# A change to a kernel

A Trainium2 kernel in raw Bass. Each change is traced through the code before it is run; then its result is given, and at the end why.

## The inputs

From the reference program:

~~~python
kernel_name = 'mk_decoder_postln_d1_seqx_r8_07e46f'
~~~

The reference program's inputs, by name, type and shape:

~~~text
x: float32 [4, 256, 256]
ctx_1024: float32 [4, 256, 128]
L0_attn_w_qkv: float32 [6144, 256]
L0_attn_w_o: float32 [256, 2048]
L0_xattn_Wq: float32 [128, 128]
L0_xattn_bq: float32 [128]
L0_xattn_Wk: float32 [128, 128]
L0_xattn_bk: float32 [128]
L0_ffn_weight: float32 [256, 256]
L0_ffn_gate_w: float32 [8, 256]
L0_ffn_A_w: float32 [8, 16, 256]
L0_ffn_B_w: float32 [8, 256, 16]
~~~

## The kernel

This version passes the check below. Parts that the changes do not touch are left out, as marked.

~~~python
from contextlib import ExitStack
import concourse.bass as bass
from concourse import mybir
F32 = mybir.dt.float32
F32R = mybir.dt.float32r
ALU = mybir.AluOpType
ACT = mybir.ActivationFunctionType
AX = mybir.AxisListType
P = 128
BATCH, SEQ, DM = 4, 256, 256
HEADS, HD, WINDOW = 16, 128, 64
CTX = 128
EXPERTS, RANK = 8, 16
LORA_ALPHA = 16.0
EPS = 1e-5
SCALE = float(HD) ** -0.5
TOK = BATCH * SEQ
KT = DM // P
TILES = TOK // P
GROUPS = HEADS // 2
SLOTS = 4
HALVES = BATCH // 2
PASS = GROUPS * 2 // SLOTS
UNITS = HALVES * PASS * SLOTS
LAST_IT = HALVES * PASS - 1
PAIR = 2 * SEQ
S0 = SEQ // 2
S1 = SEQ - WINDOW
SW = S0 + S1
FW = DM + EXPERTS + EXPERTS * RANK
PIECE = 512
QK_H0, QK_H1, WV, WO = range(4)
WARM_UP = 13
LOADED = 16
def build(nc, x_nat, x_T, ctx_T, w_qk, w_v, w_o, cross_wT, ffn_T, lora_bT,
          rope_cos, rope_sin, score_mask, identity, below, out):
    ctx = ExitStack()
    with ctx:
        def sb(name, shape, dt=F32):
            return ctx.enter_context(nc.sbuf_tensor(name, shape, dt))
        def bank(name):
            return ctx.enter_context(nc.psum_tensor(name, [P, 512], F32))
        def sem(name):
            return ctx.enter_context(nc.semaphore(name))
        x_hi = sb("x_hi", [P, KT, TOK], F32R)
        x_lo = sb("x_lo", [P, KT, TOK], F32R)
        acc = sb("acc", [P, TILES, DM])
        stage = sb("stage", [P, 4, PIECE])
        ff_sb = sb("ff_sb", [P, 2, 2, FW])
        lora = sb("lora", [P, 2, 2, PAIR // 2])
        qk_hi = sb("qk_hi", [P, 2, 2, KT, HD], F32R)
        qk_lo = sb("qk_lo", [P, 2, 2, KT, HD], F32R)
        v_hi = sb("v_hi", [P, KT, HEADS * HD], F32R)
        v_lo = sb("v_lo", [P, KT, HEADS * HD], F32R)
# ... lines 55 to 66 left out
        mix_T = sb("mix_T", [P, BATCH, 2, SEQ])
        cosT = sb("cosT", [P, PAIR])
        sinT = sb("sinT", [P, PAIR])
        mask = sb("mask", [P, SW])
        ident = sb("ident", [P, P])
        cross_w = sb("cross_w", [P, 2 * CTX + 2])
        xq_w, xk_w, xbias = cross_w[:, 0:CTX], cross_w[:, CTX:2 * CTX], cross_w[:, 2 * CTX:]
        ffn_w = sb("ffn_w", [P, KT, FW])
        lora_b = sb("lora_b", [P, DM])
        tri = sb("tri", [P, EXPERTS * EXPERTS])
        nmin = sb("nmin", [P, 2, 2])
        carrier = sb("carrier", [1, 2 * SLOTS])
        rsum = sb("rsum", [P, 2, 2])
        rinv = sb("rinv", [P, 2, 2])
        xmax = sb("xmax", [P, BATCH, 2])
        xsum = sb("xsum", [P, BATCH, 2])
        xinv = sb("xinv", [P, BATCH, 2])
        stats = sb("stats", [P, TILES, 6])
        moments = sb("moments", [P, 3, TILES, 2])
        veps = sb("veps", [P, 3, TILES])
        rstd = sb("rstd", [P, 3, TILES])
        power = sb("power", [P, 2])
        nlmax = sb("nlmax", [P, TILES])
        lexp = sb("lexp", [P, TILES, EXPERTS])
        before = sb("before", [P, TILES, EXPERTS, 2, EXPERTS])
        rank = sb("rank", [P, TILES * EXPERTS])
        chosen = sb("chosen", [P, TILES, EXPERTS])
        gsum = sb("gsum", [P, TILES])
        ginv = sb("ginv", [P, TILES])
        x_first = rope[:, 0:2, :]
        x_second = energy[:, 0:2, :, :].rearrange("p a b n -> p a (b n)")
        ctx_sb = kr[:, :, :].rearrange("p a n -> p (a n)")
        flat_vals = vals[:, :, :, :, :].rearrange("p a b c n -> p (a b c n)")
        xq_sb, xk_sb = flat_vals[:, 0:TOK], flat_vals[:, TOK:2 * TOK]
        def x1_T(part):
            i, n = part
            return energy[:, i // 2 % 2, :, i % 2 * P:(i % 2 + n) * P]
        def x2_T(part):
            i, n = part
            return energy[:, 2 + i // 2 % 2, :, i % 2 * P:(i % 2 + n) * P]
        def ff(part):
            i, n = part
            return ff_sb[:, i // 2 % 2, i % 2:i % 2 + n, :]
        def lora_t(part):
            i, n = part
            return lora[:, 0, i // 2 % 2, i % 2 * P:(i % 2 + n) * P].rearrange("p (m n) -> p m n", n=P)
        def lora_tT(part):
            i, n = part
            return lora[:, 1, i // 2 % 2, i % 2 * P:(i % 2 + n) * P]
        def rows(part):
            i, n = part
            return acc[:, i:i + n, :]
        def residual_in_bank(part):
            return part[0] >= 4
        def end(part):
            return part[0] + part[1]
# ... lines 123 to 127 left out
        last_banks_T = [bank_t[0], bank_t[1], bank_t[0], bank_t[1]]
        bank_y = dict(zip(range(4, TILES), last_banks))
        bank_x1T = {0: bank_t[1], 2: bank_t[1]} | dict(zip(range(4, TILES), last_banks_T))
        bank_xm = {0: bank_q, 2: bank_q} | bank_y
        bank_x2T = {0: bank_t[0], 2: bank_k} | dict(zip(range(4, TILES), last_banks_T))
        bank_ff = {0: bank_s, 2: [bank_q, bank_k]} | {i: [bank_x2T[i]] for i in range(4, TILES)}
        bank_lT = {0: bank_t[0], 2: bank_k} | dict(zip(range(4, TILES), last_banks_T))
        bank_f = {0: bank_q, 2: bank_q} | bank_y
        ctx_in = [sem(f"ctx_in{i}") for i in range(2)]
        xT_in, tab_in, ffn_in = (sem(n) for n in ("xT_in", "tab_in", "ffn_in"))
        piece_in = [sem(f"piece_in{i}") for i in range(4)]
        hi_done = [sem(f"hi_done{i}") for i in range(4)]
        lo_done = [sem(f"lo_done{i}") for i in range(4)]
        xhi_done, x_split = sem("xhi_done"), sem("x_split")
        xT2_in = sem("xT2_in")
        zeroed = sem("zeroed")
        xproj_ready, xproj_copied = sem("xproj_ready"), sem("xproj_copied")
        energy_ready, xmax_done, xexp_done, xinv_done, energy_done = (
            sem(n) for n in ("energy_ready", "xmax_done", "xexp_done", "xinv_done", "energy_done"))
        mix_ready, mix_copied = sem("mix_ready"), sem("mix_copied")
        q_ready, k_ready, v_ready, v_copied = (sem(n) for n in ("q_ready", "k_ready", "v_ready", "v_copied"))
        q_scaled, k_scaled, q_rotated, k_rotated = (
            sem(n) for n in ("q_scaled", "k_scaled", "q_rotated", "k_rotated"))
        scores_ready, masked_done, exp_done, rinv_done, probs_done = (
            sem(n) for n in ("scores_ready", "masked_done", "exp_done", "rinv_done", "probs_done"))
        t_ready, t_copied, o_ready = sem("t_ready"), sem("t_copied"), sem("o_ready")
        head_hi_done, head_done = sem("head_hi_done"), sem("head_done")
        last_y_ready = sem("last_y_ready")
        y_ready, y_added = sem("y_ready"), sem("y_added")
        ln_moments = [sem(f"ln_moments{i}") for i in range(3)]
        ln_stats, ln_veps = sem("ln_stats"), sem("ln_veps")
        ln_rstd = [sem(f"ln_rstd{i}") for i in range(3)]
        x1_done, x1T_ready, x1T_copied = sem("x1_done"), sem("x1T_ready"), sem("x1T_copied")
        xm_ready, x2_summed, x2_done, x2T_ready, x2T_copied = (
            sem(n) for n in ("xm_ready", "x2_summed", "x2_done", "x2T_ready", "x2T_copied"))
        ff_ready, ff_copied, base_done, lmax_done, lexp_done, gate_step, lora_done = (
            sem(n) for n in ("ff_ready", "ff_copied", "base_done", "lmax_done", "lexp_done", "gate_step",
                             "lora_done"))
        lT_ready, lT_copied, f_ready, x3_summed, x3_done = (
            sem(n) for n in ("lT_ready", "lT_copied", "f_ready", "x3_summed", "x3_done"))
        out_done = sem("out_done")
        loop_half = [0]
        def back(it, slot, n):
            turns, slot = divmod(slot - n, SLOTS)
            return (it + turns if turns else it), slot
        def present(it, slot, n):
            return not isinstance(it, int) or 0 <= SLOTS * it + slot - n < UNITS
        def first(it):
            return isinstance(it, int) and it == 0
        def half_of(it):
            return it // PASS if isinstance(it, int) else loop_half[0]
        def group_of(it, slot):
            return it * 2 + (slot // 2 - GROUPS * half_of(it))
        def wait(eng, semaphore, it, slot, each, plus):
            value = it * (each * SLOTS) + (each * slot + plus)
            if not isinstance(value, int) or value > 0:
                eng.wait_ge(semaphore, value)
        def wait_piece(eng, semaphore, it, slot, each=1):
            eng.wait_ge(semaphore, it * (2 * each) + each * (slot // 2 + 1))
        def all_steps(eng, step):
            for slot in range(SLOTS):
                step(0, slot)
            loop_half[0] = 0
            with eng.Fori(1, PASS) as it:
                for slot in range(SLOTS):
                    step(it, slot)
            for slot in range(SLOTS):
                step(PASS, slot)
            loop_half[0] = 1
            with eng.Fori(PASS + 1, 2 * PASS - 1) as it:
                for slot in range(SLOTS):
                    step(it, slot)
            for slot in range(SLOTS):
                step(LAST_IT, slot)
        B0, B1 = (0, 2), (2, 2)
        T4, T5, T6, T7 = ((i, 1) for i in range(4, TILES))
        def first_of_second_half(it, slot):
            return isinstance(it, int) and it == PASS and slot == 0
        def last(it, slot, n):
            return isinstance(it, int) and it == LAST_IT and slot == n
        def staged(piece):
            if piece == WV:
                return stage[:, piece, :].rearrange("p (k n) -> p k n", k=KT)
            return stage[:, piece, :]
        def weight_part(piece, it, slot, part):
            if piece == WV:
                return (v_hi, v_lo)[part][:, :, bass.ds(group_of(it, slot) * (2 * HD), 2 * HD)]
            if piece == WO:
                return (o_hi, o_lo)[part][:, bass.ds(group_of(it, slot) * (2 * DM), 2 * DM)]
            return (qk_hi, qk_lo)[part][:, piece, :, :, :].rearrange("p a k n -> p (a k n)")
        block = ctx.enter_context(nc.Block())
        @block.sync
        def _(sp):
            def load(piece, n, g):
                src = (w_qk[g, :, 0:PIECE], w_qk[g, :, PIECE:2 * PIECE], w_v[g, :, :], w_o[g, :, :])[piece]
                if not isinstance(n, int) or n:
                    sp.wait_ge(lo_done[piece], n)
                sp.dma_start(stage[:, piece, :], src).then_inc(piece_in[piece], 16)
            sp.dma_start(ctx_sb[:, 0:PAIR], ctx_T[:, 0:PAIR]).then_inc(ctx_in[0], 16)
            sp.dma_start(cross_w[:, :], cross_wT).then_inc(ctx_in[0], 16)
            sp.dma_start(ctx_sb[:, PAIR:2 * PAIR], ctx_T[:, PAIR:2 * PAIR]).then_inc(ctx_in[1], 16)
            sp.dma_start(x_first, x_T[:, :, 0:PAIR]).then_inc(xT_in, 16)
            load(QK_H0, 0, 0)
            sp.dma_start(cosT[:, :], rope_cos).then_inc(tab_in, 16)
            sp.dma_start(sinT[:, :], rope_sin).then_inc(tab_in, 16)
            load(QK_H1, 0, 0)
            load(WV, 0, 0)
            sp.dma_start(mask[:, :], score_mask).then_inc(tab_in, 16)
            sp.dma_start(ident[:, :], identity).then_inc(tab_in, 16)
            load(WO, 0, 0)
            sp.dma_start(acc[:, :, :], x_nat).then_inc(y_added, LOADED)
            sp.dma_start(ffn_w[:, :, :], ffn_T).then_inc(ffn_in, 16)
            sp.dma_start(lora_b[:, :], lora_bT).then_inc(ffn_in, 16)
            sp.dma_start(tri[:, :], below).then_inc(ffn_in, 16)
            load(QK_H0, 1, 1)
            load(QK_H1, 1, 1)
            load(WV, 1, 1)
            sp.wait_ge(mix_ready, BATCH)
            sp.dma_start(x_second, x_T[:, :, PAIR:2 * PAIR]).then_inc(xT2_in, 16)
            load(QK_H0, 2, 2)
            load(WO, 1, 1)
            with sp.Fori(2, GROUPS - 1) as n:
                load(QK_H1, n, n)
                load(WV, n, n)
                load(QK_H0, n + 1, n + 1)
                load(WO, n, n)
            load(QK_H1, GROUPS - 1, GROUPS - 1)
            load(WV, GROUPS - 1, GROUPS - 1)
            load(QK_H0, GROUPS, 0)
            load(WO, GROUPS - 1, GROUPS - 1)
            with sp.Fori(0, GROUPS - 1) as g:
                load(QK_H1, g + GROUPS, g)
                load(QK_H0, g + (GROUPS + 1), g + 1)
            load(QK_H1, 2 * GROUPS - 1, GROUPS - 1)
            for part in (B0, B1, T4, T5, T6, T7):
                sp.wait_ge(x3_done, end(part))
                sp.dma_start(out[:, part[0]:end(part), :], rows(part)).then_inc(out_done, 16)
            sp.wait_ge(out_done, 16 * 6)
        @block.tensor
        def _(pe):
            def three_passes(dst, w, x, first, last):
                for n, (a, b) in enumerate(((0, 0), (0, 1), (1, 0))):
                    mm = pe.matmul(dst, w[a], x[b], start=first and n == 0, stop=last and n == 2)
                return mm
            def project(dst, what, it, slot):
                pair, j = half_of(it), slot % 2
                for k in range(KT):
                    mm = three_passes(dst[:, :], (qk_hi[:, j, what, k, :], qk_lo[:, j, what, k, :]),
                                      (x_hi[:, k, pair * PAIR:(pair + 1) * PAIR],
                                       x_lo[:, k, pair * PAIR:(pair + 1) * PAIR]), k == 0, k == KT - 1)
                return mm
            def q_project(it, slot):
                wait_piece(pe, lo_done[slot % 2], it, slot)
                wait(pe, q_scaled, it, slot, 1, 0)
                project(bank_q, 0, it, slot).then_inc(q_ready, 1)
            def k_project(it, slot):
                wait(pe, k_scaled, it, slot, 1, 0)
                project(bank_k, 1, it, slot).then_inc(k_ready, 1)
            def v_project(it, slot):
                if half_of(it) == 0:
                    wait_piece(pe, lo_done[WV], it, slot)
                if first(it):
                    wait(pe, v_copied, it, slot, 1, 0)
                else:
                    wait(pe, y_added, it, slot, 1, LOADED - 3)
                for m in range(2):
# ... lines 294 to 300 left out
            def scores(it, slot):
                wait(pe, q_rotated, it, slot, 1, 1)
                wait(pe, k_rotated, it, slot, 1, 1)
                q, k = qr[:, slot % 2, :], kr[:, slot % 2, :]
                for b in range(2):
                    wait(pe, masked_done, it, slot, 2, b - 1)
                    o = b * SEQ
                    pe.matmul(bank_s[b][:, 0:S0], q[:, o:o + P], k[:, o:o + P], start=True, stop=True)
                    pe.matmul(bank_s[b][:, S0:SW], q[:, o + P:o + SEQ], k[:, o + WINDOW:o + SEQ],
                              start=True, stop=True).then_inc(scores_ready, 1)
            def transposes(it, slot):
                for b in range(2):
                    wait(pe, probs_done, it, slot, 2, b + 1)
                    wait(pe, t_copied, it, slot, 2, b - 1)
                    t, p = bank_t[b], probs[:, b, :]
                    pe.transpose(t[:, 0:P], p[:, 0:P], ident[:, :])
                    pe.transpose(t[:, P:P + WINDOW], p[0:WINDOW, P:2 * P], ident[0:WINDOW, 0:WINDOW])
                    pe.transpose(t[:, P + WINDOW:SW], p[:, 2 * P:3 * P], ident[:, :]).then_inc(t_ready, 1)
# ... lines 319 to 330 left out
            def add_residual(part, bank, stop):
                return pe.matmul(bank[:, 0:DM], ident[:, :], acc[:, part[0], :], start=False, stop=stop)
            def last_out_project(part):
                i = part[0]
                pe.wait_ge(head_done, UNITS)
                c = (i - 4) * P
                for j in range(2):
                    o = ((GROUPS - 1) * 2 + j) * DM
                    mm = three_passes(bank_y[i][:, 0:DM],
                                      (head_hi[:, 2 + j, c:c + P], head_lo[:, 2 + j, c:c + P]),
                                      [w[:, o:o + DM] for w in (o_hi, o_lo)], j == 0, False)
                pe.wait_ge(y_added, LOADED + UNITS - 5 + i // 2)
                add_residual(part, bank_y[i], True).then_inc(last_y_ready, 1)
            def out_project(it, slot):
                pair, b = divmod(slot, 2)
# ... lines 346 to 348 left out
                if present(it, slot, -3):
                    wait(pe, v_copied, *back(it, slot, -3), 1, 1)
                else:
                    wait(pe, y_added, it, slot, 1, LOADED)
                for m in range(2):
# ... lines 354 to 360 left out
            def step(it, slot):
                if last(it, slot, 2):
                    pe.wait_ge(x2_summed, end(B0))
                if first_of_second_half(it, slot):
                    pe.wait_ge(x_split, 2)
                q_project(it, slot)
                k_project(it, slot)
                if last(it, slot, 1):
                    x1_transposes(B0)
                if last(it, slot, 3):
                    x1_transposes(B1)
                    lora_transposes(B0)
                if last(it, slot, 2):
                    x2_transposes(B0)
                if first(it) and slot == 0:
                    cross_energy()
# ... lines 377 to 380 left out
                if last(it, slot, 2):
                    pe.wait_ge(masked_done, 2 * (UNITS - 3))
                    feed_forward(B0)
                if last(it, slot, 1):
                    pe.wait_ge(x1T_copied, end(B0))
                if last(it, slot, 3):
                    pe.wait_ge(x1T_copied, end(B1))
                    pe.wait_ge(lT_copied, end(B0))
                if present(it, slot, 2):
                    transposes(*back(it, slot, 2))
                if first(it) and slot == 1:
                    pe.wait_ge(mix_copied, BATCH)
                if last(it, slot, 1):
                    pe.wait_ge(q_scaled, UNITS - 2)
                    cross_mix(B0)
                if last(it, slot, 2):
                    pe.wait_ge(ff_copied, end(B0))
                if last(it, slot, 3):
                    pe.wait_ge(q_scaled, UNITS)
                    lora_add(B0)
                if present(it, slot, 1):
                    scores(*back(it, slot, 1))
# ... lines 403 to 406 left out
            def cross_project():
                for n in range(4):
                    pe.wait_ge(ctx_in[n // 2], (32, 16)[n // 2])
                    w, o = (xq_w, xk_w)[n % 2], (n // 2) * PAIR
                    pe.matmul(proj_bank[n][:, :], w[:, :], ctx_sb[:, o:o + PAIR],
                              start=True, stop=True).then_inc(xproj_ready, 1)
            def cross_energy():
                pe.wait_ge(xproj_copied, 4)
                for b in range(BATCH):
                    for m in range(2):
                        o = b * SEQ
                        mm = pe.matmul(proj_bank[b][:, m * SEQ:(m + 1) * SEQ],
                                       xq_sb[:, o + m * P:o + (m + 1) * P], xk_sb[:, o:o + SEQ],
                                       start=True, stop=True)
                    mm.then_inc(energy_ready, 1)
            def cross_transposes():
                pe.wait_ge(tab_in, 64)
                for b in range(BATCH):
                    pe.wait_ge(energy_done, b + 1)
                    for k in range(2):
                        for m in range(2):
                            c = k * SEQ + m * P
                            mm = pe.transpose(proj_bank[b][:, c:c + P], energy[:, b, m, k * P:(k + 1) * P],
                                              ident[:, :])
                    mm.then_inc(mix_ready, 1)
            def transpose_part(part, dst):
                i, n = part
                for k in range(KT):
                    for m in range(n):
                        c = (k * n + m) * P
                        mm = pe.transpose(dst[:, c:c + P], acc[:, i + m, k * P:(k + 1) * P], ident[:, :])
                return mm
            def x1_transposes(part):
                pe.wait_ge(x1_done, end(part))
                transpose_part(part, bank_x1T[part[0]]).then_inc(x1T_ready, part[1])
            def cross_mix(part):
# ... lines 443 to 452 left out
            def x2_transposes(part):
                pe.wait_ge(x2_done, end(part))
                transpose_part(part, bank_x2T[part[0]]).then_inc(x2T_ready, part[1])
# ... lines 456 to 465 left out
            def last_gates(part):
                pe.wait_ge(x2T_copied, end(part))
                for k in range(KT):
                    mm = pe.matmul(bank_x2T[part[0]][:, DM:FW], x2_T(part)[:, k, :], ffn_w[:, k, DM:FW],
                                   start=(k == 0), stop=(k == KT - 1))
                mm.then_inc(ff_ready, 1)
            def last_dense(part):
                for k in range(KT):
                    pe.matmul(bank_f[part[0]][:, 0:DM], x2_T(part)[:, k, :], ffn_w[:, k, 0:DM],
                              start=(k == 0), stop=False)
                add_residual(part, bank_f[part[0]], False)
            def lora_transposes(part):
                i, n = part
                pe.wait_ge(lora_done, end(part))
                for m in range(n):
                    mm = pe.transpose(bank_lT[i][:, m * P:(m + 1) * P], lora_t(part)[:, m, :], ident[:, :])
                mm.then_inc(lT_ready, n)
            def lora_add(part):
                i, n = part
                pe.wait_ge(lT_copied, end(part))
                for m in range(n):
                    mm = pe.matmul(bank_f[i][:, m * DM:(m + 1) * DM], lora_tT(part)[:, m * P:(m + 1) * P],
                                   lora_b[:, :], start=not residual_in_bank(part), stop=True)
                mm.then_inc(f_ready, n)
# ... lines 490 to 497 left out
            transposes(LAST_IT, 2)
            pe.wait_ge(x3_summed, end(B0))
            cross_mix(B1)
            v_project(LAST_IT, 3)
# ... lines 502 to 529 left out
            last_gates(T5)
            pe.wait_ge(ff_copied, end(T4))
            x2_transposes(T6)
            last_dense(T5)
            pe.wait_ge(ff_copied, end(T5))
            x2_transposes(T7)
            last_gates(T6)
            last_dense(T6)
            pe.wait_ge(ff_copied, end(T6))
            lora_transposes(T4)
            last_gates(T7)
            lora_add(T4)
            last_dense(T7)
            pe.wait_ge(ff_copied, end(T7))
            lora_transposes(T5)
            lora_add(T5)
# ... lines 546 to 550 left out
        def _(dve):
            def q_scale(it, slot):
                rotate(it, slot, q_ready, q_rotated, bank_q, 0).then_inc(q_scaled, 1)
            def k_scale(it, slot):
                rotate(it, slot, k_ready, k_rotated, bank_k, 2).then_inc(k_scaled, 1)
            def rotate(it, slot, ready, rotated, src, n):
                wait(dve, ready, it, slot, 1, 1)
                wait(dve, rotated, it, slot, 1, 0)
                h = HD // 2
                dve.tensor_tensor(rope[:, n, :], src[:, :], cosT[:, :], ALU.mult)
                dve.tensor_tensor(rope[0:h, n + 1, :], src[h:HD, :], sinT[h:HD, :], ALU.mult)
                return dve.tensor_tensor(rope[h:HD, n + 1, :], src[0:h, :], sinT[0:h, :], ALU.mult)
            def mask_and_max(it, slot):
                for b in range(2):
                    wait(dve, scores_ready, it, slot, 2, b + 1)
                    wait(dve, exp_done, it, slot, 2, b - 1)
                    dve.memset(carrier[0:1, 2 * slot + b:2 * slot + b + 1], 0.0)
                    for t, (a, z) in enumerate(((0, S0), (S0, SW))):
                        last = dve.tensor_tensor_reduce(masked[:, b, a:z], bank_s[b][:, a:z], mask[:, a:z],
                                                        -SCALE, 3e38, ALU.add, ALU.min, nmin[:, b, t:t + 1])
                    last.then_inc(masked_done, 1)
            def normalise(it, slot):
                for b in range(2):
                    wait(dve, exp_done, it, slot, 2, b + 1)
                    dve.reciprocal(rinv[:, b, :], rsum[:, b, :]).then_inc(rinv_done, 1)
                    wait(dve, rinv_done, it, slot, 2, b + 1)
                    dve.tensor_scalar(probs[:, b, 0:S0], probs[:, b, 0:S0], rinv[:, b, 0:1], None, ALU.mult)
                    dve.tensor_scalar(probs[:, b, P + WINDOW:], probs[:, b, P + WINDOW:], rinv[:, b, 1:2],
                                      None, ALU.mult).then_inc(probs_done, 1)
            def head_low(it, slot):
                wait(dve, head_hi_done, it, slot, 1, 1)
                dve.tensor_tensor(head_lo[:, slot, :], bank_o[:, :], head_hi[:, slot, :].bitcast(F32),
                                  ALU.subtract).then_inc(head_done, 1)
            def add_output(it, slot):
                wait(dve, y_ready, it, slot, 1, 1)
                wait(dve, y_added, it, slot, 1, LOADED)
                sums = rows((4 * half_of(it) + 2 * (slot % 2), 2)).rearrange("p m n -> p (m n)")
                dve.tensor_tensor(sums, bank_vy[:, :], sums, ALU.add).then_inc(y_added, 1)
            def cross_max(b):
                dve.wait_ge(energy_ready, b + 1)
                dve.tensor_reduce(xmax[:, b, :], proj_bank[b][:, :].rearrange("p (m n) -> p m n", m=2),
                                  AX.X, ALU.max, negate=True).then_inc(xmax_done, 1)
            def cross_normalise(b):
                dve.wait_ge(xexp_done, b + 1)
                dve.reciprocal(xinv[:, b, :], xsum[:, b, :]).then_inc(xinv_done, 1)
                dve.wait_ge(xinv_done, b + 1)
                for m in range(2):
                    last = dve.tensor_scalar(energy[:, b, m, :], energy[:, b, m, :], xinv[:, b, m:m + 1],
                                             None, ALU.mult)
                last.then_inc(energy_done, 1)
            def split_x_first():
                dve.wait_ge(xT_in, 16)
                dve.tensor_copy(x_hi[:, :, 0:PAIR], x_first).then_inc(xhi_done, 1)
                dve.wait_ge(xhi_done, 1)
                dve.tensor_tensor(x_lo[:, :, 0:PAIR], x_first, x_hi[:, :, 0:PAIR].bitcast(F32),
                                  ALU.subtract).then_inc(x_split, 1)
            def step(it, slot):
# ... lines 608 to 616 left out
                if last(it, slot, 0):
                    norm_sums(0, B0)
                    norm_sums(0, B1)
                if last(it, slot, 1):
                    ln2_sums(B0)
                if last(it, slot, 2):
                    gating(B0)
                if last(it, slot, 3):
                    ln3_sums(B0)
                if present(it, slot, 1):
                    normalise(*back(it, slot, 1))
                if last(it, slot, 0):
                    norm_apply(0, B0, x1_done)
                if last(it, slot, 1):
                    norm_apply(1, B0, x2_done)
                if present(it, slot, 4):
                    add_output(*back(it, slot, 4))
                if present(it, slot, 2):
                    head_low(*back(it, slot, 2))
                if last(it, slot, 1):
                    norm_apply(0, B1, x1_done)
                if last(it, slot, 3):
                    norm_apply(2, B0, x3_done)
            counted = 0
            def summed(part, m):
                return bank_y[m][:, 0:DM] if residual_in_bank(part) else acc[:, m, :]
            def norm_sums(norm, part):
                nonlocal counted
                i, n = part
                for m in range(i, i + n):
                    dve.bn_stats(stats[:, m, :], summed(part, m)).then_inc(ln_stats, 1)
                counted += n
                dve.wait_ge(ln_stats, counted)
                for m in range(i, i + n):
                    last = dve.bn_aggr(moments[:, norm, m, :], stats[:, m, :])
                last.then_inc(ln_moments[norm], n)
            def norm_apply(norm, part, done):
                dve.wait_ge(ln_rstd[norm], end(part))
                for m in range(part[0], end(part)):
                    dve.tensor_scalar(acc[:, m, :], summed(part, m), moments[:, norm, m, 0:1],
                                      rstd[:, norm, m:m + 1], ALU.subtract, ALU.mult).then_inc(done, 1)
            def last_sums(norm, part, ready, value):
                dve.wait_ge(ready, value)
                norm_sums(norm, part)
            def ln2_sums(part):
                i, n = part
                dve.wait_ge(x1_done, end(part))
                dve.wait_ge(xm_ready, end(part))
                dve.tensor_tensor(rows(part), bank_xm[i][:, 0:n * DM].rearrange("p (m n) -> p m n", m=n),
                                  rows(part), ALU.add).then_inc(x2_summed, n)
                dve.wait_ge(x2_summed, end(part))
                norm_sums(1, part)
            gates = 0
            def counted_gate(instruction):
                nonlocal gates
                gates += 1
                instruction.then_inc(gate_step, 1)
                return gates
            def gating(part):
                (i, n), e8, z = part, EXPERTS, end(part)
                f = ff(part)
                logit = f[:, :, DM:DM + e8]
                dve.wait_ge(ff_copied, z)
                dve.tensor_reduce(nlmax[:, i:z], logit, AX.X, ALU.max, negate=True).then_inc(lmax_done, n)
                for t in range(i, z):
                    other = logit[:, t - i, :].unsqueeze(1).to_broadcast([P, e8, e8])
                    mine = logit[:, t - i, :].unsqueeze(2).to_broadcast([P, e8, e8])
                    larger, equal = before[:, t, :, 0, :], before[:, t, :, 1, :]
                    compared = counted_gate(dve.tensor_tensor(equal, other, mine, ALU.is_equal))
                    dve.tensor_tensor(larger, other, mine, ALU.is_gt)
                    dve.wait_ge(gate_step, compared)
                    made = counted_gate(dve.tensor_tensor(
                        equal, equal, tri[:, :].rearrange("p (e f) -> p e f", f=e8), ALU.mult))
                dve.wait_ge(gate_step, made)
                made = counted_gate(dve.tensor_reduce(
                    rank[:, i * e8:z * e8], before[:, i:z, :, :, :].rearrange("p m e t f -> p (m e) (t f)"),
                    AX.X, ALU.add))
                dve.wait_ge(lexp_done, z)
                dve.wait_ge(gate_step, made)
                for t in range(i, z):
                    made = counted_gate(dve.scalar_tensor_tensor(
                        chosen[:, t, :], rank[:, t * e8:(t + 1) * e8], 1.5, lexp[:, t, :], ALU.is_lt, ALU.mult,
                        accum_out=gsum[:, t:t + 1]))
                dve.wait_ge(gate_step, made)
                made = counted_gate(dve.reciprocal(ginv[:, i:z], gsum[:, i:z]))
                dve.wait_ge(gate_step, made)
                for t in range(i, z):
                    dve.scalar_tensor_tensor(lora_t(part)[:, t - i, :].rearrange("p (e r) -> p e r", e=e8),
                                             f[:, t - i, DM + e8:FW].rearrange("p (e r) -> p e r", e=e8),
                                             ginv[:, t:t + 1],
                                             chosen[:, t, :].unsqueeze(2).to_broadcast([P, e8, RANK]),
                                             ALU.mult, ALU.mult).then_inc(lora_done, 1)
            def ln3_sums(part):
                i, n = part
                dve.wait_ge(base_done, end(part))
                dve.wait_ge(f_ready, end(part))
                dve.tensor_tensor(rows(part), bank_f[i][:, 0:n * DM].rearrange("p (m n) -> p m n", m=n),
                                  rows(part), ALU.add).then_inc(x3_summed, n)
                dve.wait_ge(x3_summed, end(part))
                norm_sums(2, part)
            for b in range(2):
                dve.memset(probs[:, b, P:P + WINDOW], 0.0).then_inc(zeroed, 1)
            dve.memset(power[:, :], -0.5).then_inc(zeroed, 1)
            split_x_first()
            dve.wait_ge(x_split, 1)
            dve.wait_ge(tab_in, 64)
            all_steps(dve, step)
            mask_and_max(LAST_IT, 3)
            normalise(LAST_IT, 3)
            ln2_sums(B1)
            head_low(LAST_IT, 2)
            norm_apply(1, B1, x2_done)
            add_output(LAST_IT, 0)
            head_low(LAST_IT, 3)
            add_output(LAST_IT, 1)
            last_sums(0, T4, last_y_ready, 1)
            last_sums(0, T5, last_y_ready, 2)
            norm_apply(0, T4, x1_done)
            last_sums(0, T6, last_y_ready, 3)
            norm_apply(0, T5, x1_done)
            last_sums(0, T7, last_y_ready, 4)
            norm_apply(0, T6, x1_done)
            norm_apply(0, T7, x1_done)
            last_sums(1, T4, xm_ready, end(T4))
            gating(B1)
            norm_apply(1, T4, x2_done)
            last_sums(1, T5, xm_ready, end(T5))
            last_sums(1, T6, xm_ready, end(T6))
            norm_apply(1, T5, x2_done)
            last_sums(1, T7, xm_ready, end(T7))
            norm_apply(1, T6, x2_done)
            norm_apply(1, T7, x2_done)
            gating(T4)
            ln3_sums(B1)
            gating(T5)
            norm_apply(2, B1, x3_done)
            last_sums(2, T4, f_ready, end(T4))
            gating(T6)
            norm_apply(2, T4, x3_done)
            last_sums(2, T5, f_ready, end(T5))
            gating(T7)
            norm_apply(2, T5, x3_done)
            last_sums(2, T6, f_ready, end(T6))
            last_sums(2, T7, f_ready, end(T7))
            norm_apply(2, T6, x3_done)
            norm_apply(2, T7, x3_done)
        @block.scalar
        def _(act):
            def weight_high(piece, it, slot):
                wait_piece(act, piece_in[piece], it, slot, 16)
                if piece in (QK_H0, QK_H1):
                    wait(act, k_ready, it, slot, 1, -1)
                act.activation(weight_part(piece, it, slot, 0), staged(piece), ACT.Copy).then_inc(hi_done[piece], 1)
            def copy_probs(it, slot):
                for b in range(2):
                    wait(act, t_ready, it, slot, 2, b + 1)
                    wait(act, o_ready, it, slot, 2, b - 1)
                    act.activation(probs_T[:, b, :], bank_t[b][:, 0:SW], ACT.Copy).then_inc(t_copied, 1)
            def head_high(it, slot):
                wait(act, o_ready, it, slot, 2, 2)
                if not first(it):
                    wait(act, y_added, it, 2 * (slot // 2), 1, LOADED - 2)
                act.activation(head_hi[:, slot, :], bank_o[:, :], ACT.Copy).then_inc(head_hi_done, 1)
            def exps(it, slot):
                for b in range(2):
                    wait(act, masked_done, it, slot, 2, b + 1)
                    wait(act, t_ready, it, slot, 2, b - 1)
                    act.activation(probs[:, b, 0:S0], masked[:, b, 0:S0], ACT.Exp, bias=nmin[:, b, 0:1],
                                   scale=-1.0, accum_out=rsum[:, b, 0:1])
                    act.activation(probs[:, b, P + WINDOW:], masked[:, b, S0:SW], ACT.Exp, bias=nmin[:, b, 1:2],
                                   scale=-1.0, accum_out=rsum[:, b, 1:2]).then_inc(exp_done, 1)
            def copy_values(it, slot):
                pair, b = divmod(slot, 2)
                wait(act, v_ready, it, slot, 1, 1)
                wait(act, o_ready, it, 2 * pair, 2, -4)
                act.activation(vals[:, pair, b, :, :].rearrange("p m n -> p (m n)"), bank_vy[:, :],
                               ACT.Copy).then_inc(v_copied, 1)
            def step(it, slot):
# ... lines 795 to 799 left out
                if last(it, slot, 1):
                    copy_x1T(B0)
                if last(it, slot, 3):
                    copy_x1T(B1)
                    copy_loraT(B0)
                if last(it, slot, 2):
                    copy_x2T(B0)
                if first(it) and slot == 2:
                    act.wait_ge(xT2_in, 16)
# ... lines 809 to 815 left out
                if last(it, slot, 2):
                    copy_ff(B0)
                if present(it, slot, 2):
                    copy_probs(*back(it, slot, 2))
                if present(it, slot, 1):
                    exps(*back(it, slot, 1))
                if last(it, slot, 2):
                    gate_exps(B0)
                if present(it, slot, 2):
                    head_high(*back(it, slot, 2))
            def cross_exps():
                for b in range(BATCH):
                    act.wait_ge(xmax_done, b + 1)
                    for m in range(2):
                        last = act.activation(energy[:, b, m, :], proj_bank[b][:, m * SEQ:(m + 1) * SEQ], ACT.Exp,
                                              bias=xmax[:, b, m:m + 1], accum_out=xsum[:, b, m:m + 1])
                    last.then_inc(xexp_done, 1)
            def copy_mix():
                for b in range(BATCH):
                    act.wait_ge(mix_ready, b + 1)
                    act.activation(mix_T[:, b, :, :].rearrange("p k n -> p (k n)"), proj_bank[b][:, :],
                                   ACT.Copy).then_inc(mix_copied, 1)
            def add_bias(n):
                act.wait_ge(xproj_ready, n + 1)
                act.wait_ge(ctx_in[0], 32)
                dst, o = (xq_sb, xk_sb)[n % 2], (n // 2) * PAIR
                act.activation(dst[:, o:o + PAIR], proj_bank[n][:, :], ACT.Identity,
                               bias=xbias[:, n % 2:n % 2 + 1]).then_inc(xproj_copied, 1)
            def copy_T(src, dst, part, copied):
                n = part[1] * P
                act.activation(dst, src[:, 0:KT * n].rearrange("p (k n) -> p k n", k=KT),
                               ACT.Copy).then_inc(copied, part[1])
            def copy_x1T(part):
                act.wait_ge(x1T_ready, end(part))
                copy_T(bank_x1T[part[0]], x1_T(part), part, x1T_copied)
            def copy_x2T(part):
                act.wait_ge(x2T_ready, end(part))
                copy_T(bank_x2T[part[0]], x2_T(part), part, x2T_copied)
            def copy_ff(part):
                o = DM if residual_in_bank(part) else 0
                for m in range(part[1]):
                    act.wait_ge(ff_ready, part[0] + m + 1)
                    act.activation(ff(part)[:, m, o:FW], bank_ff[part[0]][m][:, o:FW],
                                   ACT.Copy).then_inc(ff_copied, 1)
            def gate_exps(part):
                act.wait_ge(lmax_done, end(part))
                for m in range(part[1]):
                    i = part[0] + m
                    act.activation(lexp[:, i, :], ff(part)[:, m, DM:DM + EXPERTS], ACT.Exp,
                                   bias=nlmax[:, i:i + 1]).then_inc(lexp_done, 1)
            def copy_loraT(part):
                act.wait_ge(lT_ready, end(part))
                act.activation(lora_tT(part), bank_lT[part[0]][:, 0:part[1] * P],
                               ACT.Copy, scale=LORA_ALPHA).then_inc(lT_copied, part[1])
            add_bias(0)
            weight_high(QK_H0, 0, 0)
            for n in (1, 2, 3):
                add_bias(n)
            act.wait_ge(zeroed, 3)
            all_steps(act, step)
            copy_probs(LAST_IT, 2)
            exps(LAST_IT, 3)
            copy_values(LAST_IT, 3)
            head_high(LAST_IT, 2)
            copy_probs(LAST_IT, 3)
            head_high(LAST_IT, 3)
            copy_x2T(B1)
            copy_x1T(T4)
            copy_x1T(T5)
            copy_ff(B1)
            copy_x1T(T6)
            copy_x1T(T7)
            gate_exps(B1)
            copy_loraT(B1)
            copy_x2T(T4)
            copy_x2T(T5)
            copy_ff(T4)
            copy_ff(T5)
            copy_x2T(T6)
            gate_exps(T4)
            copy_x2T(T7)
            copy_ff(T6)
            copy_loraT(T4)
            gate_exps(T5)
            copy_ff(T7)
            copy_loraT(T5)
            gate_exps(T6)
            copy_loraT(T6)
            gate_exps(T7)
            copy_loraT(T7)
        @block.gpsimd
        def _(pool):
            def weight_low(piece, it, slot):
                wait_piece(pool, hi_done[piece], it, slot)
                pool.tensor_tensor(weight_part(piece, it, slot, 1), staged(piece),
                                   weight_part(piece, it, slot, 0).bitcast(F32),
                                   ALU.subtract).then_inc(lo_done[piece], 1)
            def rotate(it, slot, scaled, n, dst, rotated):
                wait(pool, scaled, it, slot, 1, 1)
                wait(pool, scores_ready, it, slot, 2, -2)
                pool.tensor_tensor(dst[:, slot % 2, :], rope[:, n, :], rope[:, n + 1, :],
                                   ALU.add).then_inc(rotated, 1)
            def step(it, slot):
                if present(it, slot, -1):
                    ahead = back(it, slot, -1)
                    weight_low(ahead[1] % 2, *ahead)
                if half_of(it) == 0:
                    weight_low((WV, WO)[slot % 2], it, slot)
                rotate(it, slot, q_scaled, 0, qr, q_rotated)
                rotate(it, slot, k_scaled, 2, kr, k_rotated)
                if first(it) and slot == 2:
                    pool.wait_ge(xhi_done, 2)
                    pool.tensor_tensor(x_lo[:, :, PAIR:2 * PAIR], x_second,
                                       x_hi[:, :, PAIR:2 * PAIR].bitcast(F32), ALU.subtract).then_inc(x_split, 1)
                if last(it, slot, 0):
                    inverse_std(0, B0)
                    inverse_std(0, B1)
                if last(it, slot, 1):
                    inverse_std(1, B0)
                if last(it, slot, 2):
                    add_dense(B0)
                if last(it, slot, 3):
                    inverse_std(2, B0)
            count = 0
            def inverse_std(norm, part):
                nonlocal count
                i, z = part[0], end(part)
                pool.wait_ge(ln_moments[norm], z)
                pool.tensor_scalar(veps[:, norm, i:z], moments[:, norm, i:z, 1], EPS, None,
                                   ALU.add).then_inc(ln_veps, 1)
                count += 1
                pool.wait_ge(ln_veps, count)
                pool.tensor_tensor(rstd[:, norm, i:z], veps[:, norm, i:z], power[:, 0:z - i],
                                   ALU.pow).then_inc(ln_rstd[norm], z - i)
            def add_dense(part):
                pool.wait_ge(ff_copied, end(part))
                pool.tensor_tensor(rows(part), rows(part), ff(part)[:, :, 0:DM],
                                   ALU.add).then_inc(base_done, part[1])
            pool.wait_ge(zeroed, 3)
            weight_low(QK_H0, 0, 0)
            all_steps(pool, step)
            inverse_std(1, B1)
            for part in (T4, T5, T6, T7):
                inverse_std(0, part)
            inverse_std(1, T4)
            add_dense(B1)
            for part in (T5, T6, T7):
                inverse_std(1, part)
            inverse_std(2, B1)
            for part in (T4, T5, T6, T7):
                inverse_std(2, part)
def kernel(**inputs):
    import numpy as np
    import concourse.bacc as bacc
    from concourse.bass_utils import run_bass_kernel_spmd
    f32 = np.float32
    a = {k: np.asarray(v) for k, v in inputs.items()}
    x = a["x"].reshape(TOK, DM)
    wqkv, inner = a["L0_attn_w_qkv"], HEADS * HD
    qk = wqkv[:2 * inner].reshape(2, GROUPS, 2, HD, KT, P)
    v = wqkv[2 * inner:].reshape(GROUPS, 2 * HD, KT, P)
    o = a["L0_attn_w_o"].reshape(DM, GROUPS, 2, HD)
    lay = {
        "x_nat": x.reshape(TILES, P, DM).transpose(1, 0, 2),
        "x_T": x.reshape(TOK, KT, P).transpose(2, 1, 0),
        "ctx_T": a["ctx_1024"].reshape(TOK, CTX).T,
        "w_qk": qk.transpose(1, 5, 2, 0, 4, 3).reshape(GROUPS, P, 2 * PIECE),
        "w_v": v.transpose(0, 3, 2, 1).reshape(GROUPS, P, PIECE),
        "w_o": o.transpose(1, 3, 2, 0).reshape(GROUPS, P, PIECE),
        "cross_wT": np.concatenate([a["L0_xattn_Wq"].T, a["L0_xattn_Wk"].T,
                                    np.stack([a["L0_xattn_bq"], a["L0_xattn_bk"]], axis=1)], axis=1),
        "ffn_T": np.concatenate([a["L0_ffn_weight"], a["L0_ffn_gate_w"],
                                 a["L0_ffn_A_w"].reshape(EXPERTS * RANK, DM)], axis=0)
                   .reshape(FW, KT, P).transpose(2, 1, 0),
        "lora_bT": a["L0_ffn_B_w"].transpose(0, 2, 1).reshape(EXPERTS * RANK, DM),
    }
    half = HD // 2
    inv_freq = (f32(1.0) / f32(10000.0) ** (np.arange(0, HD, 2, dtype=f32) / f32(HD))).astype(f32)
    angle = inv_freq[:, None] * np.arange(SEQ, dtype=f32)[None, :]
    cos, sin = np.cos(angle).astype(f32), np.sin(angle).astype(f32)
    query = np.arange(P)[:, None]
    key0, key1 = np.arange(S0)[None, :], np.arange(WINDOW, SEQ)[None, :]
    seen = np.concatenate([(key0 <= query) & (key0 > query - WINDOW),
                           (key1 <= query + P) & (key1 > query + P - WINDOW)], axis=1)
    expert = np.arange(EXPERTS)
    lay |= {
        "rope_cos": np.tile(np.concatenate([cos, cos]), (1, 2)),
        "rope_sin": np.tile(np.concatenate([sin, -sin]), (1, 2)),
        "score_mask": np.where(seen, f32(0), f32(-1e30)),
        "identity": np.eye(P, dtype=f32),
        "below": np.tile((expert[None, :] < expert[:, None]).astype(f32).reshape(1, -1), (P, 1)),
    }
    nc = bacc.Bacc("TRN2", target_bir_lowering=False, num_devices=1)
    arrays, args = {}, []
    for name, value in lay.items():
        arrays[name + "_dram"] = np.ascontiguousarray(value)
        args.append(nc.dram_tensor(name + "_dram", value.shape, F32, kind="ExternalInput").ap())
    args.append(nc.dram_tensor("out_dram", (P, TILES, DM), F32, kind="ExternalOutput").ap())
    build(nc, *args)
    r = run_bass_kernel_spmd(nc, [arrays], core_ids=[0])
    got = r.results[0]["out_dram"]
    return np.ascontiguousarray(got.transpose(1, 0, 2)).reshape(BATCH, SEQ, DM)
~~~

## The check

Each version is built for the chip and then run in the instruction-level simulator with its race detector on. The run must end, and the outputs must be finite and agree with the reference within bounds. A version can fail by a data race, a semaphore race, a deadlock, NaN or inf, wrong values, a read of memory that it has not written, or a refusal by the build. The simulator fills memory that was never written with NaN and refuses most reads of bytes that still belong to an earlier tile.

## Change 1, to the kernel above

~~~diff
--- before.py
+++ after.py
@@ -30,7 +30,7 @@
 FW = DM + EXPERTS + EXPERTS * RANK
 PIECE = 512
 QK_H0, QK_H1, WV, WO = range(4)
-WARM_UP = 13
+WARM_UP = 15
 LOADED = 16
 def build(nc, x_nat, x_T, ctx_T, w_qk, w_v, w_o, cross_wT, ffn_T, lora_bT,
           rope_cos, rope_sin, score_mask, identity, below, out):
@@ -85,6 +85,7 @@
         moments = sb("moments", [P, 3, TILES, 2])
         veps = sb("veps", [P, 3, TILES])
         rstd = sb("rstd", [P, 3, TILES])
+        nshift = sb("nshift", [P, 3, TILES])
         power = sb("power", [P, 2])
         nlmax = sb("nlmax", [P, TILES])
         lexp = sb("lexp", [P, TILES, EXPERTS])
@@ -160,6 +161,7 @@
         x1_done, x1T_ready, x1T_copied = sem("x1_done"), sem("x1T_ready"), sem("x1T_copied")
         xm_ready, x2_summed, x2_done, x2T_ready, x2T_copied = (
             sem(n) for n in ("xm_ready", "x2_summed", "x2_done", "x2T_ready", "x2T_copied"))
+        shift_done = sem("shift_done")
         ff_ready, ff_copied, base_done, lmax_done, lexp_done, gate_step, lora_done = (
             sem(n) for n in ("ff_ready", "ff_copied", "base_done", "lmax_done", "lexp_done", "gate_step",
                              "lora_done"))
@@ -731,12 +733,8 @@
             add_output(LAST_IT, 1)
             last_sums(0, T4, last_y_ready, 1)
             last_sums(0, T5, last_y_ready, 2)
-            norm_apply(0, T4, x1_done)
             last_sums(0, T6, last_y_ready, 3)
-            norm_apply(0, T5, x1_done)
             last_sums(0, T7, last_y_ready, 4)
-            norm_apply(0, T6, x1_done)
-            norm_apply(0, T7, x1_done)
             last_sums(1, T4, xm_ready, end(T4))
             gating(B1)
             norm_apply(1, T4, x2_done)
@@ -749,16 +747,12 @@
             gating(T4)
             ln3_sums(B1)
             gating(T5)
-            norm_apply(2, B1, x3_done)
             last_sums(2, T4, f_ready, end(T4))
             gating(T6)
-            norm_apply(2, T4, x3_done)
             last_sums(2, T5, f_ready, end(T5))
             gating(T7)
-            norm_apply(2, T5, x3_done)
             last_sums(2, T6, f_ready, end(T6))
             last_sums(2, T7, f_ready, end(T7))
-            norm_apply(2, T6, x3_done)
             norm_apply(2, T7, x3_done)
         @block.scalar
         def _(act):
@@ -841,6 +835,15 @@
                 dst, o = (xq_sb, xk_sb)[n % 2], (n // 2) * PAIR
                 act.activation(dst[:, o:o + PAIR], proj_bank[n][:, :], ACT.Identity,
                                bias=xbias[:, n % 2:n % 2 + 1]).then_inc(xproj_copied, 1)
+            shifts = 0
+            def norm_apply(norm, part, done):
+                nonlocal shifts
+                shifts += part[1]
+                act.wait_ge(shift_done, shifts)
+                for m in range(part[0], end(part)):
+                    src = bank_y[m][:, 0:DM] if residual_in_bank(part) else acc[:, m, :]
+                    act.activation(acc[:, m, :], src, ACT.Identity, bias=nshift[:, norm, m:m + 1],
+                                   scale=rstd[:, norm, m:m + 1]).then_inc(done, 1)
             def copy_T(src, dst, part, copied):
                 n = part[1] * P
                 act.activation(dst, src[:, 0:KT * n].rearrange("p (k n) -> p k n", k=KT),
@@ -880,12 +883,16 @@
             copy_probs(LAST_IT, 3)
             head_high(LAST_IT, 3)
             copy_x2T(B1)
+            norm_apply(0, T4, x1_done)
             copy_x1T(T4)
+            norm_apply(0, T5, x1_done)
             copy_x1T(T5)
             copy_ff(B1)
+            norm_apply(0, T6, x1_done)
             copy_x1T(T6)
+            gate_exps(B1)
+            norm_apply(0, T7, x1_done)
             copy_x1T(T7)
-            gate_exps(B1)
             copy_loraT(B1)
             copy_x2T(T4)
             copy_x2T(T5)
@@ -900,9 +907,13 @@
             copy_ff(T7)
             copy_loraT(T5)
             gate_exps(T6)
+            norm_apply(2, B1, x3_done)
             copy_loraT(T6)
             gate_exps(T7)
+            norm_apply(2, T4, x3_done)
             copy_loraT(T7)
+            norm_apply(2, T5, x3_done)
+            norm_apply(2, T6, x3_done)
         @block.gpsimd
         def _(pool):
             def weight_low(piece, it, slot):
@@ -947,6 +958,11 @@
                 pool.wait_ge(ln_veps, count)
                 pool.tensor_tensor(rstd[:, norm, i:z], veps[:, norm, i:z], power[:, 0:z - i],
                                    ALU.pow).then_inc(ln_rstd[norm], z - i)
+            def shift(norm, part):
+                pool.wait_ge(ln_rstd[norm], end(part))
+                for m in range(part[0], end(part)):
+                    pool.tensor_scalar(nshift[:, norm, m:m + 1], moments[:, norm, m, 0:1], rstd[:, norm, m:m + 1],
+                                       -1.0, ALU.mult, ALU.mult).then_inc(shift_done, 1)
             def add_dense(part):
                 pool.wait_ge(ff_copied, end(part))
                 pool.tensor_tensor(rows(part), rows(part), ff(part)[:, :, 0:DM],
@@ -955,15 +971,26 @@
             weight_low(QK_H0, 0, 0)
             all_steps(pool, step)
             inverse_std(1, B1)
+            inverse_std(0, T4)
+            shift(0, T4)
+            inverse_std(0, T5)
+            shift(0, T5)
+            inverse_std(0, T6)
+            shift(0, T6)
+            inverse_std(0, T7)
+            shift(0, T7)
+            add_dense(B1)
             for part in (T4, T5, T6, T7):
-                inverse_std(0, part)
-            inverse_std(1, T4)
-            add_dense(B1)
-            for part in (T5, T6, T7):
                 inverse_std(1, part)
             inverse_std(2, B1)
-            for part in (T4, T5, T6, T7):
-                inverse_std(2, part)
+            shift(2, B1)
+            inverse_std(2, T4)
+            shift(2, T4)
+            inverse_std(2, T5)
+            shift(2, T5)
+            inverse_std(2, T6)
+            shift(2, T6)
+            inverse_std(2, T7)
 def kernel(**inputs):
     import numpy as np
     import concourse.bacc as bacc
~~~

### Trace

1. The hunks, in order.
   - `WARM_UP` goes from 13 to 15. No printed line uses it.
   - An SBUF tensor `nshift` [P, 3, TILES] is added.
   - A semaphore `shift_done` is added.
   - The DVE tail loses `norm_apply(0, T4..T7, x1_done)` and `norm_apply(2, B1/T4/T5/T6, x3_done)`, but keeps `norm_apply(2, T7, x3_done)`.
   - Scalar gains its own `norm_apply`, which reads `bank_y` or `acc`, `nshift` and `rstd`, writes `acc`, and increments `x1_done` or `x3_done`.
   - The scalar tail gains eight calls, and `gate_exps(B1)` moves ahead of `copy_x1T(T7)`.
   - Pool gains `shift`. Its tail interleaves `shift` with `inverse_std`, and `add_dense(B1)` moves ahead of `inverse_std(1, T4)`.

2. Space and names. `nshift` holds 3*8*4 = 96 bytes per partition, which is small growth. One more semaphore is added; the printed ones number under the 256 on the core, of which some are reserved. The scalar `norm_apply` and its `shifts` live inside the scalar function, and `nonlocal` finds `shifts` there. The DVE function of the same name is in another scope.

3. Operand legality. Pool's `shift` reads `moments`, `rstd` and an immediate, all outside PSUM, so the rule in the Trainium skill (PSUM page) that GpSimd cannot touch PSUM is kept. Scalar reads PSUM `bank_y[m][:, 0:DM]` and writes fp32 `acc` in SBUF, with [P, 1] scale and bias. The value is x*rstd + (-mean*rstd), the same normalisation as (x - mean)*rstd.

4. Does every `nshift` read follow its write? Pool's shift order is norm 0: T4, T5, T6, T7 (counts 1, 2, 3, 4), then norm 2: B1 (5, 6), T4 7, T5 8, T6 9. Scalar's `shifts` runs 1, 2, 3, 4, then 6, 7, 8, 9 in the same part order. Each wait needs exactly the increments of its own part and those before it, and one engine makes them all. `shift` waits `ln_rstd[norm]` at `end(part)`, 5 for T4 and 4 for B1 of norm 2, so `rstd` has landed. `moments` is covered by the `ln_moments` wait in `inverse_std`.

5. Memory order of the norm 0 applies. Scalar's read of `bank_y[4]` follows the chain `last_y_ready`, bn_stats, `ln_moments[0]` >= 5, `ln_rstd[0]`, `shift_done`. The PE read of `acc[:, 4, :]` in `add_residual` is complete by `last_y_ready`, so overwriting that row is ordered. `bn_stats` of T4 has finished because DVE waited on `ln_stats` before `bn_aggr`. Later tiles use other entries of `last_banks`, whose definition is left out.

6. Does `x1_done` now mix two engines unsafely? DVE makes increments 1 to 4 for B0 and B1, and scalar makes 5 to 8. The first scalar increment needs `shift_done` >= 1, hence `ln_moments[0]` >= 5, hence a DVE instruction issued after `ln2_sums(B1)`, which itself executed `dve.wait_ge(x1_done, end(part))` with value 4. All four DVE increments precede the fifth, so each value keeps one meaning.

7. Waits and cycles. `add_dense(B1)` waits `ff_copied` >= 4, and pool reaches `inverse_std(1, T4)` only afterwards. `copy_ff(B1)` on scalar follows `norm_apply(0, T5)`, which needs only the T5 sums. No printed link returns from there to pool's later work. Whether PE asks for `x1_done` of T6 ahead of `feed_forward(B1)`, or of T7 ahead of `cross_mix(T4)`, sits in left-out lines 502 to 529, so a cycle there can be neither shown nor excluded.

8. The norm 2 data. For B1, `ln3_sums(B1)` waits `base_done` and `f_ready`, then sums and aggregates; scalar applies after shift count 6. Rows 2 and 3 of `acc` therefore have ordered writers. For T4 to T6 the source is `bank_y[m]`, sampled by bn_stats first and then read by scalar after the shift. These are ordered too.

9. Does `x3_done` keep one meaning per value? The increments are: DVE for B0 (2), scalar for B1 (2), T4, T5 and T6 (1 each), DVE for T7 (1). SP waits `x3_done` at `end(part)`: 2, 4, 5, 6, 7, 8, and sends out `rows(part)` after each.
   - DVE's T7 apply has one wait, `dve.wait_ge(ln_rstd[norm], end(part))`, that is `ln_rstd[2]` >= 8.
   - That comes from pool's `inverse_std(2, T7)`, which follows `shift(2, T6)` in pool's order. `shift` makes scalar's T6 apply possible but does not wait for it.
   - `inverse_std(2, T7)` waits `ln_moments[2]` >= 8, made by DVE after `f_ready` >= 8. PE reaches that through `lT_copied` >= 8.
   - `copy_loraT(T7)` on scalar stands after `norm_apply(2, T4, x3_done)` but before `norm_apply(2, T5, x3_done)` and `norm_apply(2, T6, x3_done)`.
   So B1 and T4 are ordered before the T7 increment, and T5 and T6 are not.

10. Run with numbers. After T4 the count is 5. If the T7 increment lands while T5's apply is pending, the count is 6, and SP's wait for T5 is met although `acc[:, 5, :]` still holds the old row. If T5 is done and T6 is not, the count is 7 through T5 and T7, and SP sends `acc[:, 6, :]` before scalar has written it. The architecture page of the Trainium skill says engines run in parallel and synchronise only through semaphores, so queue position on scalar gives DVE no order. In the old code all eight increments came from DVE's in-order queue.

11. Does likely timing close it? Scalar's T6 apply will probably finish before pool's T7 pair and DVE's apply, so the values may well come out right. That is duration, not an order; no wait joins scalar's T5 and T6 increments to DVE's T7 increment. The waits at 6 and 7 can be met by different sets of increments.

12. Weighing. The missing order on `x3_done` holds in every schedule and is visible to a race detector. The early output DMA against scalar's write of `acc` is its consequence, met through the same waits, so the semaphore fault ranks first. A deadlock in the unseen PE lines is only possible. The forecast is failure by a semaphore race on `x3_done`, at SP's waits for T5 and T6.

Verdict before the run: it fails with a semaphore race (chance of passing: 6 in 100).

### Result

The version failed with a semaphore race.

~~~text
SemaphoreRace: DVE (I-3146) increments semaphore 179:x3_done from 7 to 8 and is not ordered after SP (I-155)'s wait for it >= 6, which can be met by Activation (I-3903) (incremented it to 6) and also by this update: on hardware the wait may pass after either.
~~~

## Trying a fix

Step 9 found this: DVE's update from 7 to 8 is `norm_apply(2, T7, x3_done)`, Activation's update to 6 is T5's apply, and SP's wait for 6 is T5's. DVE must wait for 7 first, so that T6's increment is covered too.

~~~diff
--- before.py
+++ after.py
@@ -754,4 +754,5 @@
             last_sums(2, T6, f_ready, end(T6))
             last_sums(2, T7, f_ready, end(T7))
+            dve.wait_ge(x3_done, end(T6))
             norm_apply(2, T7, x3_done)
         @block.scalar
~~~

The seven increments that `x3_done` >= 7 needs are B0's, B1's and those of T4 to T6, so DVE's eighth follows them all and SP's waits for 6 and 7 keep their meaning. Scalar's T6 apply needs only `shift_done` >= 9, which does not depend on DVE's last apply, so no cycle forms. The remaining risk is a fault that the first report hid, likely in left-out lines. Chance of passing: 90 in 100.

The patched version passed the check.

The pass confirms the order on `x3_done` in the simulator; the patched version was not run on a chip. The patch cures the fault but gives up overlap of DVE's T7 apply with scalar's T5 and T6 applies. "DVE must wait for 7" is too strong: moving T7's apply to scalar behind T6's, with a `shift(2, T7)` on Pool for it, would also order it. "Needs only `shift_done` >= 9" is false: T6's apply also queues behind `copy_loraT(T7)`, which waits `lT_ready` >= 8.

## Why change 1 failed

An increment that a wait did not count is safe if it is ordered after the wait, or after the increments that the wait counted; it races only when it is ordered after neither. Before the change, DVE's in-order queue made every `x3_done` increment. After it, DVE's T7 increment is ordered neither after SP's waits for 6 and 7 nor after scalar's T5 and T6 increments, which those waits are meant to count. A chip is exposed too: by the architecture page, engines synchronise only through semaphores, and an early wait could send an `acc` row before scalar writes it. That outcome is not run.

The trace in hindsight. The forecast was right, and by the real cause. Steps 9 and 10 decided it and hold: the T4 increment is ordered before T7's, which fits a report at SP's wait for T5 rather than at the one for T4.

Step 7 says that `norm_apply(0, T5)` "needs only the T5 sums", which is false: it also queues behind scalar's `copy_x2T(B1)` and `copy_x1T(T4)`, which wait for PE. The verdict does not rest on this.

Step 7 left a deadlock in the left-out PE lines 502 to 529 open. The patched version, with the same PE lines and one more DVE wait, passed, so no such deadlock exists there.

Step 9's path through `lora_add` for T7 rests on left-out call lines, though the printed `f_ready` wait supports it. Step 11's remark about likely timing fits the message: in the simulated run DVE's update came last. Timing on a chip is not run.

To carry over. When work that increments a counting semaphore is split between two engines, check for each wait that every increment it is not meant to count is ordered after that wait, or after the increments that it is meant to count. If a tail part stays on the old engine, trace whether its own waits reach the other engine's last increments or the waits that count them.
